# A change to a kernel

A Trainium2 kernel in raw Bass. Each change is traced through the code before it is run; then its result is given, and at the end why.

## The inputs

From the reference program:

~~~python
kernel_name = 'mk_seq_preln_d2_jaxref_r8_1a0a92'
~~~

The reference program's inputs, by name, type and shape:

~~~text
L0_attn_hidden_states: float32 [8, 512, 128]
L0_attn_w_q: float32 [32, 128]
L0_attn_w_k: float32 [32, 128]
L0_attn_w_v: float32 [32, 128]
L0_attn_w_o: float32 [128, 32]
L0_attn_gate: float32 [1]
L0_attn_memory: float32 [32, 32]
L0_attn_memory_norm: float32 [32]
L0_ffn_router_w: float32 [160, 128]
L0_ffn_expert_bias: float32 [160]
L0_ffn_w_gate: float32 [160, 64, 128]
L0_ffn_w_down: float32 [160, 128, 64]
L0_ffn_w_gate_shared: float32 [64, 128]
L0_ffn_w_down_shared: float32 [128, 64]
L1_attn_Wq: float32 [128, 128]
L1_attn_bq: float32 [128]
L1_attn_Wk: float32 [128, 128]
L1_attn_bk: float32 [128]
L1_attn_Wv: float32 [128, 128]
L1_attn_bv: float32 [128]
L1_attn_Wo: float32 [128, 128]
L1_attn_bo: float32 [128]
L1_ffn_w_freq_real: float32 [128, 128]
L1_ffn_w_freq_imag: float32 [128, 128]
L1_ffn_bias: float32 [128]
~~~

## The kernel

This version passes the check below. Parts that the changes do not touch are left out, as marked.

~~~python
from contextlib import ExitStack
import numpy as np
import concourse.bass as bass
# ... lines 4 to 9 stand in the diff
NB, SEQ, H = 8, 512, 128
P = 128
NT = SEQ // P
DM = 32
NE, INTER = 160, 64
NP = NE // 2
NJ = NP + 1
GE = 32
NG = NE // GE
PPG = GE // 2
NH, HD = 16, 8
HALF = 64
WIN = P + 2 * HALF
NU = NT * NH // 2
LN_EPS, EPS, GATE_EPS = 1e-5, 1e-6, 1e-9
# ... lines 25 to 35 stand in the diff
        out[name] = (at, at + width)
        at += width
# ... lines 38 to 44 stand in the diff
CAUSAL, NUM, TCOMB, OPROJ = QKV0 + 4, QKV0 + 6, QKV0 + 8, QKV0 + 9
LN2_B, T2, ROUTER = OPROJ + 2, OPROJ + 3, OPROJ + 4
TOPK, GATES, CT = ROUTER + 1, ROUTER + 3, 79
# ... lines 48 to 54 left out
def window(t):
    lo, hi = max(0, P * t - HALF), min(SEQ, P * t + P + HALF)
    return lo, hi, lo - (P * t - HALF)
def chunk(t, c):
    if t == 0 and c == 0:
        return HALF, HALF
# ... lines 61 to 67 stand in the diff
        def sem(name):
            return ctx.enter_context(nc.semaphore(name))
        zp = ctx.enter_context(nc.psum_tensor("zp", [P, 2, SEQ], F32))
        gp = ctx.enter_context(nc.psum_tensor("gp", [P, 2, SEQ], F32))
        yp = ctx.enter_context(nc.psum_tensor("yp", [P, SEQ], F32))
        side = ctx.enter_context(nc.psum_tensor("side", [P, 3, SEQ], F32))
        pa = sb("pa", [P, WIDTH_A])
        pb = sb("pb", [P, WIDTH_B])
        pc = sb("pc", [P, PPG * P + P], BF16)
        a = {n: pa[:, lo:hi] for n, (lo, hi) in COL_A.items()}
# ... lines 78 to 96 stand in the diff
        ve = [sb(f"ve{n}", [P, NT]) for n in range(4)]
        rstd = [sb(f"rstd{n}", [P, NT]) for n in range(4)]
        xh01, xh23 = sb("xh01", [P, NT, P]), sb("xh23", [P, NT, P])
# ... lines 100 to 102 left out
        xT = sb("xT", [P, SEQ])
        x1T = x3T = xT
        low, sg = sb("low", [DM, 2, SEQ]), sb("sg", [DM, 2, SEQ])
# ... lines 106 to 113 stand in the diff
        lg, key, rep, ex = (sb(n, [P, NT, NE]) for n in ("lg", "key", "rep", "ex"))
        sel = rep
        ex1 = prob = wt = cw = ex
        r1 = lg
# ... lines 118 to 125 stand in the diff
        mn = sb("mn", [P, 2, 2])
        pT = sb("pT", [P, 2, 4, P])
        rd = sb("rd", [P, NH])
        cx = sb("cx", [P, NT, P])
        cxT = sb("cxT", [P, SEQ])
# ... lines 131 to 157 stand in the diff
        @block.sync
        def _(sp):
            def load_x(b):
                sp.wait_ge(s_x1, b)
                sp.dma_start(xin[:, :, :], xv[b]).then_inc(s_x, 16)
# ... lines 163 to 174 stand in the diff
                if before:
                    sp.wait_ge(s_o, i)
                    sp.dma_start(ov[i - 1], osb[:, :, :]).then_inc(s_out, 16)
            def epilogue():
                sp.wait_ge(s_o, NB)
                sp.dma_start(ov[NB - 1], osb[:, :, :]).then_inc(s_out, 16)
                sp.wait_ge(s_out, 16 * NB)
            run_batches(sp, lambda: None, iteration, epilogue)
        @block.tensor
        def _(pe):
            def transposes(bank, src):
                for t in range(NT):
# ... lines 187 to 200 stand in the diff
                pe.wait_ge(s_cT, 3 * b)
                if before:
                    pe.wait_ge(s_cx, NT * (b - 1))
                transposes(2, lambda t: xh[0][:, t, :]).then_inc(f_T1, 1)
            def l0_qkv(b, before):
                pe.wait_ge(s_x1T, b + 1)
                if before:
                    pe.wait_ge(s_x4T, b - 1)
                    pe.wait_ge(s_o, b - 1)
# ... lines 210 to 252 left out
            def l0_router(b):
                pe.wait_ge(s_x2T, b + 1)
# ... lines 255 to 258 left out
            def l0_cT(b):
                pe.wait_ge(s_parts, b + 1)
                pe.wait_ge(s_lg, b + 1)
                for g in range(NG):
                    bank = side[:, g // 2, :].bitcast(BF16)
# ... lines 264 to 267 left out
                    if g % 2 or g == NG - 1:
                        last.then_inc(f_cT, 1)
            def l1_Ty(b, gates):
                pe.wait_ge(s_ysb, b + 1)
                pe.wait_ge(s_cT, 3 * gates)
                if isinstance(b, int) and b == NB - 1:
                    pe.wait_ge(s_o, b)
                transposes(0, lambda t: ysb[:, t * P:(t + 1) * P]).then_inc(f_Ty, 1)
# ... lines 276 to 312 stand in the diff
                    for cc in ((1, 0) if t == 0 else (0, 1)):
                        col, rows = chunk(t, cc)
                        last = pe.transpose(side[0:rows, 1, (2 * k + cc) * P:(2 * k + cc + 1) * P],
                                            pr[:, w % 2, k, col:col + rows], a["ident"])
                last.then_inc(f_pT, 1)
# ... lines 318 to 329 stand in the diff
                                         va[0:rows, t + cc, h, :], start=(cc == 0), stop=(cc == 1))
                if hp == NH // 2 - 1:
                    last.then_inc(f_pv, 1)
            def l1_Tctx(b):
                pe.wait_ge(s_cx, NT * b + NT)
                pe.wait_ge(s_sm, NU * b + NU)
                transposes(0, lambda t: cx[:, t, :]).then_inc(f_Tctx, 1)
# ... lines 337 to 340 left out
            def l1_proj(b):
                pe.wait_ge(s_cxT, b + 1)
                pe.wait_ge(s_pT, NU * b + NU)
                project(f_proj, cxT, c["wo"])
            def l1_T4(b):
                pe.wait_ge(s_xh[3], b + 1)
                transposes(0, lambda t: xh[3][:, t, :]).then_inc(f_T4, 1)
            def l1_ffn(b):
# ... lines 349 to 387 stand in the diff
                if 0 <= w - 1 < NU:
                    turn_probs(b, w - 1)
# ... lines 390 to 399 left out
            def linear(b, s, before):
# ... lines 401 to 412 left out
                if s == T2:
                    l0_T2(b)
                if s == ROUTER:
                    l0_router(b)
# ... lines 417 to 426 stand in the diff
                    if before:
# ... lines 428 to 435 stand in the diff
                setup()
                pe.wait_ge(s_memn, 1)
                pe.wait_ge(s_ones, 2)
                for s in range(NJ):
                    linear(0, s, False)
                pe.wait_ge(s_wds, 1)
            def epilogue():
                for s in range(NJ):
# ... lines 444 to 446 left out
        def _(act):
            def setup():
                act.wait_ge(s_a, 16)
                act.activation(sg_gate[:, 0:1], a["gate"], ACT.Exp, scale=-1.0).then_inc(s_gate, 1)
                act.wait_ge(s_f1, 1)
                act.activation(rT[:, :, :], side[:, 1:3, 0:P], ACT.Copy).then_inc(s_rT, 1)
                act.wait_ge(s_f2, 1)
                act.activation(ffn[:, :], side[:, 1, 0:P], ACT.Copy, scale=1.0 / H).then_inc(s_ffnw, 1)
            def out_of_psum(dst, bank, full, value, done):
                act.wait_ge(full, value)
                act.activation(dst, side[:, bank, :], ACT.Copy).then_inc(done, 1)
            def linear(b, s):
                if s == T1:
                    out_of_psum(x1T[:, :], 2, f_T1, b + 1, s_x1T)
                if s == QKV0:
                    act.wait_ge(f_v0, b + 1)
                    act.activation(va0[:, :, 0:DM], side[:, 2, 0:NT * DM].rearrange("p (t e) -> p t e", t=NT),
                                   ACT.Copy).then_inc(s_v0, 1)
# ... lines 465 to 467 left out
                if s == CAUSAL:
                    for bank, kt in enumerate((0, 1, 2)):
                        act.wait_ge(s_ATd, 4 * b + (1, 2, 4)[bank])
                        act.activation(AT[:, at_cols[kt] + P:at_cols[kt + 1]],
                                       side[:, bank, P:SEQ - kt * P], ACT.Copy).then_inc(s_ATc, 1)
                if s == TCOMB:
                    act.wait_ge(f_Tcomb, b + 1)
# ... lines 475 to 480 stand in the diff
                if s == CT:
                    act.wait_ge(s_cTc, b)
                    for k in range(3):
                        act.wait_ge(f_cT, 3 * b + k + 1)
                        n = 2 if k < 2 else 1
                        act.activation(cTn[0:3 * GE, 2 * k:2 * k + n, :].rearrange("p g t -> p (g t)"),
                                       side[0:3 * GE, k, :].bitcast(BF16)[:, 0:n * SEQ], ACT.Copy).then_inc(s_cT, 1)
            def banded(b, s):
# ... lines 489 to 497 stand in the diff
                    probs(b, w - 1)
                if s == POST:
                    out_of_psum(cxT[:, :], 0, f_Tctx, b + 1, s_cxT)
                if s == T4:
                    out_of_psum(x4T[:, :], 0, f_T4, b + 1, s_x4T)
            def exps(b, w):
                lo, hi, off = window(w // (NH // 2))
# ... lines 505 to 509 left out
            def probs(b, w):
                t = w // (NH // 2)
                act.wait_ge(f_pT, NU * b + w + 1)
                src = side[:, 1, :].rearrange("p (k q) -> p k q", k=4)
                if 0 < t < NT - 1:
                    act.activation(pT[:, w % 2, :, :], src, ACT.Copy).then_inc(s_pT, 1)
                    return
                for cc in range(2):
# ... lines 518 to 537 stand in the diff
                        act.activation(x1c[:, :, :], x1n[:, :, :], ACT.Copy).then_inc(s_x1c, 1)
                    if before:
# ... lines 540 to 552 stand in the diff
        @block.vector
        def _(dve):
# ... lines 555 to 557 left out
            def setup():
                dve.memset(va0[:, :, DM:DM + 1], 1.0).then_inc(s_ones, 1)
                dve.memset(va[:, :, :, HD:HD + 1], 1.0).then_inc(s_ones, 1)
                dve.wait_ge(s_a, 16)
                dve.wait_ge(s_gate, 1)
                link(dve.tensor_scalar(sg_gate[:, 1:2], sg_gate[:, 0:1], 1.0, None, ALU.add))
                link(dve.reciprocal(sg_gate[:, 2:3], sg_gate[:, 1:2]))
                link(dve.tensor_scalar(sg_gate[:, 3:4], sg_gate[:, 2:3], -1.0, 1.0, ALU.mult, ALU.add))
                link(dve.tensor_reduce(flag[:, 0:1], a["normrow"], AX.X, ALU.add))
                link(dve.tensor_scalar(flag[:, 1:2], flag[:, 0:1], EPS, None, ALU.is_ge))
# ... lines 568 to 576 stand in the diff
                for t in range(NT):
                    last = dve.bn_aggr(mv[n][:, t, :], stats[n][:, t, :])
                last.then_inc(s_var[n], 1)
            def norm_apply(n, src, b):
                dve.wait_ge(s_rstd[n], b + 1)
                for t in range(NT):
                    last = dve.tensor_scalar(xh[n][:, t, :], src[:, t, :], mv[n][:, t, 0:1], rstd[n][:, t:t + 1],
                                             ALU.subtract, ALU.mult)
# ... lines 585 to 587 left out
            def linear(b, s):
# ... lines 589 to 596 left out
                if s == QKV0 + 2:
                    dve.wait_ge(s_elu, b + 1)
                    dve.scalar_tensor_tensor(sg[:, :, :], side[0:DM, 0:2, :], 0.0, elu[:, :, :], ALU.max,
                                             ALU.add).then_inc(s_sg, 1)
                if s == CAUSAL:
                    for bank, kt in ((0, 0), (1, 1), (2, 2), (2, 3)):
                        dve.wait_ge(f_AT, 3 * b + bank + 1)
                        at = 2 * P if kt == 3 else 0
                        dve.tensor_tensor(AT[:, at_cols[kt]:at_cols[kt] + P], side[:, bank, at:at + P], a["causal"],
                                          ALU.mult).then_inc(s_ATd, 1)
                if s == NUM:
# ... lines 608 to 612 left out
                    for dst, lo in ((cmA, 0), (cmB, NT)):
                        link(dve.tensor_tensor(dst[:, :, :], v[:, lo:lo + NT, 0:DM],
                                               rc[:, lo:lo + NT].unsqueeze(2).to_broadcast([P, NT, DM]), ALU.mult),
                             wait=(lo == NT))
                    dve.tensor_tensor(comb[:, :, :], cmA[:, :, :], cmB[:, :, :], ALU.add).then_inc(s_comb, 1)
                if s == OPROJ:
                    dve.wait_ge(f_oproj, b + 1)
                    dve.wait_ge(s_x1c, b)
                    dve.tensor_tensor(x1n[:, :, :], tiles(side[:, 2, :]), xin[:, :, :], ALU.add).then_inc(s_x1, 1)
                    dve.wait_ge(s_x1, b + 1)
# ... lines 623 to 628 stand in the diff
                                      a["ebias"].unsqueeze(1).to_broadcast([P, 2, 2 * NE]), ALU.add).then_inc(s_lg, 1)
                    dve.wait_ge(s_lg, b + 1)
                    link(dve.tensor_scalar(key[:, :, :], lg[:, :, :], SAT, -87.0, ALU.min, ALU.max))
                if s == TOPK:
                    for t in range(NT):
                        link(dve.max(top[:, t, :], key[:, t, :]), wait=(t == NT - 1))
                    for t in range(NT):
                        link(dve.match_replace(rep[:, t, :], top[:, t, :], key[:, t, :], -BIG), wait=(t == NT - 1))
                if s == TOPK + 1:
                    dve.wait_ge(s_ex, b + 1)
                    dve.tensor_scalar(ex1[:, :, :], ex[:, :, :], 1.0, None, ALU.add)
                    link(dve.tensor_tensor(sel[:, :, :], rep[:, :, :], key[:, :, :], ALU.not_equal))
                    dve.reciprocal(prob[:, :, :], ex1[:, :, :]).then_inc(s_prob, 1)
                if s == GATES:
                    dve.wait_ge(s_wt, b + 1)
# ... lines 644 to 650 stand in the diff
                    dve.wait_ge(f_Ty, b + 1)
                    dve.wait_ge(s_x1c, b + 1)
                    dve.tensor_tensor(x2[:, :, :], tiles(side[:, 0, :]), x1c[:, :, :], ALU.add).then_inc(s_x2, 1)
                    dve.wait_ge(s_x2, b + 1)
# ... lines 655 to 674 stand in the diff
                    t = (w - 2) // (NH // 2)
                    dve.wait_ge(f_pv, NT * b + t + 1)
                    v = side[:, 2, 0:NH * (HD + 1)].rearrange("p (h e) -> p h e", h=NH)
                    link(dve.reciprocal(rd[:, :].unsqueeze(2), v[:, :, HD:HD + 1]))
                    dve.tensor_tensor(cx[:, t, :].rearrange("p (h e) -> p h e", h=NH), v[:, :, 0:HD],
                                      rd[:, :].unsqueeze(2).to_broadcast([P, NH, HD]), ALU.mult).then_inc(s_cx, 1)
                if s == PROJ:
                    dve.wait_ge(f_proj, b + 1)
                    dve.wait_ge(s_x2b, b + 1)
                    dve.tensor_tensor(x3[:, :, :], tiles(side[:, 1, :]), x2b[:, :, :], ALU.add).then_inc(s_x3, 1)
                    dve.wait_ge(s_x3, b + 1)
# ... lines 686 to 688 left out
                if s == FFN:
                    dve.wait_ge(f_ffn, b + 1)
                    dve.wait_ge(s_x3b, b + 1)
                    dve.tensor_tensor(osb[:, :, :], tiles(side[:, 1, :]), x3b[:, :, :], ALU.add).then_inc(s_o, 1)
            def values(m, bank, at):
                lo, hi = chunk_tokens(m)
                n = hi - lo
                return dve.tensor_tensor(va[0:n, m, :, 0:HD],
                                         side[0:n, bank, at:at + P].rearrange("p (h e) -> p h e", h=NH),
                                         c["bv"][0:n].rearrange("p (h e) -> p h e", h=NH), ALU.add)
# ... lines 699 to 702 left out
            def masked(b, w):
                lo, hi, off = window(w // (NH // 2))
                n = hi - lo
# ... lines 706 to 720 stand in the diff
                        dve.wait_ge(s_cT, 3 * i + 3)
                        dve.wait_ge(s_g, NP * i)
                        dve.tensor_copy(cTc[0:3 * GE, :, :], cTn[0:3 * GE, :, :]).then_inc(s_cTc, 1)
# ... lines 724 to 737 stand in the diff
                    if after and s < NJ:
                        linear(i + 1, s)
                if before:
                    dve.wait_ge(s_out, 16 * i)
            def prologue():
                setup()
                for s in range(NJ):
                    linear(0, s)
                late_setup()
            def epilogue():
                for s in range(NJ):
                    if 0 <= s - UNITS < NU:
                        wait_scores(NB - 1, s - UNITS)
# ... lines 751 to 753 left out
        def _(pool):
# ... lines 755 to 759 left out
            def linear(b, s):
# ... lines 761 to 764 left out
                if s == TOPK + 1:
                    pool.wait_ge(s_prob, b + 1)
                    pool.tensor_tensor(wt[:, :, :], prob[:, :, :], sel[:, :, :], ALU.mult).then_inc(s_wt, 1)
                if s == GATES:
                    pool.wait_ge(s_sc, b + 1)
# ... lines 770 to 779 left out
                    pool.tensor_tensor(parts[:, :, :, 2, :], grouped(r1), parts[:, :, :, 1, :],
                                       ALU.subtract).then_inc(s_parts, 1)
            def banded(b, s):
                bias = lambda n: c[n].unsqueeze(1).to_broadcast([P, NT, P])
                if s == Y_BACK:
                    inverse_root(2, b)
                    pool.tensor_tensor(x2b[:, :, :], x2[:, :, :], bias("bo"), ALU.add).then_inc(s_x2b, 1)
                if s == PROJ:
# ... lines 788 to 797 stand in the diff
                for s in range(NJ):
                    linear(0, s)
                pool.wait_ge(s_b, 16)
            def epilogue():
                for s in range(NJ):
                    banded(NB - 1, s)
            run_batches(pool, prologue, iteration, epilogue)
def packed(pack, parts):
    cols, width = columns(pack)
    out = np.zeros((P, width), np.float32)
# ... lines 808 to 818 stand in the diff
        spread[row, for_expert * INTER:(for_expert + 1) * INTER] = 1.0
# ... lines 820 to 827 stand in the diff
           L0_attn_memory_norm, L0_ffn_router_w, L0_ffn_expert_bias, L0_ffn_w_gate, L0_ffn_w_down,
           L0_ffn_w_gate_shared, L0_ffn_w_down_shared, L1_attn_Wq, L1_attn_bq, L1_attn_Wk, L1_attn_bk, L1_attn_Wv,
           L1_attn_bv, L1_attn_Wo, L1_attn_bo, L1_ffn_w_freq_real, L1_ffn_w_freq_imag, L1_ffn_bias):
# ... lines 831 to 833 left out
    const, spread = shape_constants()
    rows = lambda v, n=P: np.broadcast_to(np.asarray(v)[None, :], (n, np.asarray(v).shape[0]))
    T = lambda v: np.asarray(v).T
    col = lambda v: np.asarray(v)[:, None]
    bias2 = np.concatenate([np.asarray(L0_ffn_expert_bias)] * 2)
    in_a = packed(PACK_A, {
# ... lines 840 to 856 stand in the diff
    build(nc, *aps, out)
    r = run_bass_kernel_spmd(nc, [arrays], core_ids=[0])
    return r.results[0]["out_y"]
~~~

## The check

Each version is built for the chip and then run in the instruction-level simulator with its race detector on. The run must end, and the outputs must be finite and agree with the reference within bounds. A version can fail by a data race, a semaphore race, a deadlock, NaN or inf, wrong values, a read of memory that it has not written, or a refusal by the build. The simulator fills memory that was never written with NaN and refuses most reads of bytes that still belong to an earlier tile.

## Change 1, to the kernel above

~~~diff
--- before.py
+++ after.py
@@ -4,6 +4,7 @@
 from concourse import mybir
 F32 = mybir.dt.float32
 BF16 = mybir.dt.bfloat16
+F16 = mybir.dt.float16
 ALU = mybir.AluOpType
 ACT = mybir.ActivationFunctionType
 AX = mybir.AxisListType
@@ -25,11 +26,14 @@
 ROUTED_SCALE = 2.5
 SAT = 16.64
 BIG = 1e30
+WS = 16.0
+CH = 8
+NCH = NP // CH
 PACK_A = [("ident", P), ("wq0", DM), ("wk0", DM), ("wv0", DM), ("causal", P), ("router", NE), ("ebias", 2 * NE),
           ("gate", 1), ("mhalf", NT), ("eps", NT), ("wo0", P), ("mem", DM), ("norm", 1), ("normrow", DM)]
-PACK_B = [("wq", P), ("wk", P), ("wv", P), ("wo", P), ("band", WIN), ("bv", P), ("bo", P), ("fbias", P), ("bq", 1),
-          ("bk", 1), ("headmask", 4), ("cos", P), ("sin", P), ("nsin", P), ("fr", P), ("fi", P), ("wgs", INTER),
-          ("wds", P)]
+PACK_B = [("wqk", 8 * P), ("wv", P), ("wo", P), ("band", WIN), ("bv", P), ("bo", P), ("fbias", P), ("bqk", 8),
+          ("rest", 2), ("wgs", INTER), ("wds", P)]
+PACK_D = [("cos", P), ("sin", P), ("nsin", P), ("fr", P), ("fi", P)]
 def columns(pack):
     at, out = 0, {}
     for name, width in pack:
@@ -38,7 +42,8 @@
     return out, at
 COL_A, WIDTH_A = columns(PACK_A)
 COL_B, WIDTH_B = columns(PACK_B)
-Y_BACK, LN3_B, T3, QKV, V4, UNITS = 0, 2, 3, 4, 6, 7
+COL_D, WIDTH_D = columns(PACK_D)
+Y_BACK, LN3_B, T3, QKV, UNITS = 0, 2, 3, 4, 9
 POST = UNITS + NU + 3
 PROJ, LN4_B, T4, FFN = POST + 1, POST + 3, POST + 4, POST + 5
 LN1_A, LN1_B, T1, QKV0 = POST, POST + 2, POST + 3, POST + 6
@@ -61,7 +66,10 @@
     return c * P, HALF if (t == NT - 1 and c == 1) else P
 def chunk_tokens(m):
     return max(0, P * m - HALF), min(SEQ, P * m + HALF)
-def build(nc, x, pack_a, pack_b, pack_c, w_up, w_down, out):
+def heads(w):
+    hp = w % (NH // 2)
+    return [(4 * g + hp % 4, g, hp % 4) for g in (2 * (hp // 4), 2 * (hp // 4) + 1)]
+def build(nc, x, pack_a, pack_b, pack_c, pack_d, w_up, w_down, out):
     with ExitStack() as ctx:
         def sb(name, shape, dt=F32):
             return ctx.enter_context(nc.sbuf_tensor(name, shape, dt))
@@ -78,19 +86,20 @@
         c = {n: pb[:, lo:hi] for n, (lo, hi) in COL_B.items()}
         spread = pc[:, 0:PPG * P]
         identb = pc[:, PPG * P:]
-        wup = sb("wup", [P, NE * INTER])
-        wdn = sb("wdn", [P, NP, P])
+        wup = sb("wup", [P, 2, NP, P], F16)
+        wdn = sb("wdn", [P, 2, NP, P], F16)
+        wgs, wds = sb("wgs", [P, 2, INTER], F16), sb("wds", [INTER, 2, P], F16)
         sg_gate = sb("sg_gate", [P, 4])
         flag = sb("flag", [P, 2])
         memn = sb("memn", [DM, DM + 1])
-        wds = sb("wds", [INTER, P])
+        bqk_rest = sb("bqk_rest", [P, 8])
         rT = sb("rT", [P, 2, P])
         ffn = sb("ffn", [P, P])
-        x2Tn, x2Tc = sb("x2Tn", [P, SEQ]), sb("x2Tc", [P, SEQ])
+        x2Tn = sb("x2Tn", [P, SEQ])
+        x2Sn, x2Sc = sb("x2Sn", [P, 2, SEQ], F16), sb("x2Sc", [P, 2, SEQ], F16)
         cTn, cTc = sb("cTn", [P, NG, SEQ], BF16), sb("cTc", [P, NG, SEQ], BF16)
-        tb = sb("tb", [P, 2, SEQ])
-        ub = sb("ub", [P, 3, SEQ])
-        hb = sb("hb", [P, 3, SEQ])
+        tb = sb("tb", [P, 4, SEQ])
+        hh = sb("hh", [P, 3, 2, SEQ], F16)
         ysb = sb("ysb", [P, SEQ])
         stats = [sb(f"stats{n}", [P, NT, 6]) for n in range(4)]
         mv = [sb(f"mv{n}", [P, NT, 2]) for n in range(4)]
@@ -106,8 +115,9 @@
         elu = low
         va0 = sb("va0", [P, NT, DM + 1])
         at_cols = [0, SEQ, SEQ + 3 * P, SEQ + 5 * P, SEQ + 6 * P]
-        qm = sb("qm", [P, 4, SEQ])
-        AT = qm[:, :, :].rearrange("p a b -> p (a b)")
+        qk = sb("qk", [P, 8, SEQ], F16)
+        qt = sb("qt", [P, 2, SEQ], F16)
+        AT = qk[:, :, :].rearrange("p a b -> p (a b)").bitcast(F32)
         dn, rc = sb("dn", [P, 8]), sb("rc", [P, 8])
         cmA, cmB, comb = sb("cmA", [P, NT, DM]), sb("cmB", [P, NT, DM]), sb("comb", [P, NT, DM])
         cbT = sb("cbT", [DM, SEQ])
@@ -118,8 +128,9 @@
         top = sb("top", [P, NT, 8])
         tot = sb("tot", [P, 4, NT])
         parts = sb("parts", [P, NT, NG, 3, GE], BF16)
-        x2, x2b, x3, x3b = (sb(n, [P, NT, P]) for n in ("x2", "x2b", "x3", "x3b"))
-        kT = sb("kT", [P, SEQ])
+        rows = sb("rows", [P, 4, NT, P])
+        x2, x2b, x3, x3b = (rows[:, k] for k in range(4))
+        stage = rows[:, :, :, :].rearrange("p (s a) t e -> p s (a t e)", s=2)
         va = sb("va", [P, NT + 1, NH, HD + 1])
         sm = sb("sm", [P, 2, 2, WIN])
         pr = sm
@@ -131,27 +142,35 @@
         x4T = cxT
         osb = sb("osb", [P, NT, P])
         s_a, s_b, s_c, s_x, s_out = sem("s_a"), sem("s_b"), sem("s_c"), sem("s_x"), sem("s_out")
-        s_w = [sem(f"s_w{g}") for g in range(NG)]
+        s_d = sem("s_d")
+        s_w = [sem(f"s_w{k}") for k in range(2)]
+        s_wr, s_wl = sem("s_wr"), sem("s_wl")
         s_gate, s_memn, s_rT, s_wds = sem("s_gate"), sem("s_memn"), sem("s_rT"), sem("s_wds")
         s_f1, s_f2, s_ffnw, s_ones = sem("s_f1"), sem("s_f2"), sem("s_ffnw"), sem("s_ones")
         s_z, s_t, s_u, s_g, s_h, s_y = (sem(n) for n in ("s_z", "s_t", "s_u", "s_g", "s_h", "s_y"))
+        s_hr, s_hl = sem("s_hr"), sem("s_hl")
+        s_x2r, s_x2S = sem("s_x2r"), sem("s_x2S")
+        f_qk, s_qt, s_qk = sem("f_qk"), sem("s_qt"), sem("s_qk")
+        s_wgr = sem("s_wgr")
         s_ysb, s_x2Tc, s_cTc, s_x1c = sem("s_ysb"), sem("s_x2Tc"), sem("s_cTc"), sem("s_x1c")
         s_var = [sem(f"s_var{n}") for n in range(4)]
         s_rstd = [sem(f"s_rstd{n}") for n in range(4)]
         s_xh = [sem(f"s_xh{n}") for n in range(4)]
         (f_T1, f_qk0, f_v0, f_num, f_Tcomb, f_oproj, f_T2, f_router, f_cT) = (
             sem(n) for n in ("f_T1", "f_qk0", "f_v0", "f_num", "f_Tcomb", "f_oproj", "f_T2", "f_router", "f_cT"))
-        (f_Ty, f_T3, f_q, f_k, f_v, f_v4, f_Tctx, f_proj, f_T4, f_ffn) = (
-            sem(n) for n in ("f_Ty", "f_T3", "f_q", "f_k", "f_v", "f_v4", "f_Tctx", "f_proj", "f_T4", "f_ffn"))
+        (f_Ty, f_T3, f_v, f_v4, f_Tctx, f_proj, f_T4, f_ffn) = (
+            sem(n) for n in ("f_Ty", "f_T3", "f_v", "f_v4", "f_Tctx", "f_proj", "f_T4", "f_ffn"))
         (s_x1T, s_low, s_elu, s_sg, s_v0, s_comb, s_cbT, s_x1, s_x2T, s_lg, s_ex, s_prob, s_wt, s_sc,
          s_parts) = (sem(n) for n in (
              "s_x1T", "s_low", "s_elu", "s_sg", "s_v0", "s_comb", "s_cbT", "s_x1", "s_x2T", "s_lg", "s_ex",
              "s_prob", "s_wt", "s_sc", "s_parts"))
-        (s_x2, s_x2b, s_x3T, s_qm, s_kT, s_v, s_v4, s_cxT, s_x3, s_x3b, s_x4T, s_o) = (sem(n) for n in (
-            "s_x2", "s_x2b", "s_x3T", "s_qm", "s_kT", "s_v", "s_v4", "s_cxT", "s_x3", "s_x3b", "s_x4T", "s_o"))
+        (s_x2, s_x2b, s_x3T, s_v, s_v4, s_cxT, s_x3, s_x3b, s_x4T, s_o) = (sem(n) for n in (
+            "s_x2", "s_x2b", "s_x3T", "s_v", "s_v4", "s_cxT", "s_x3", "s_x3b", "s_x4T", "s_o"))
         f_AT, s_ATd, s_ATc, s_cT = sem("f_AT"), sem("s_ATd"), sem("s_ATc"), sem("s_cT")
         f_sc, s_sm, s_pr, f_pT, s_pT = sem("f_sc"), sem("s_sm"), sem("s_pr"), sem("f_pT"), sem("s_pT")
         f_pv, s_cx = sem("f_pv"), sem("s_cx")
+        pd = qk[:, :, :].rearrange("p a b -> p (a b)").bitcast(F32)[:, 0:WIDTH_D]
+        d = {n: pd[:, lo:hi] for n, (lo, hi) in COL_D.items()}
         xv = x.rearrange("b (t p) h -> b p t h", p=P)
         ov = out.rearrange("b (t p) h -> b p t h", p=P)
         block = ctx.enter_context(nc.Block())
@@ -163,12 +182,13 @@
             load_x(0)
             sp.dma_start(pa[:, :], pack_a).then_inc(s_a, 16)
             sp.dma_start(pc[:, :], pack_c).then_inc(s_c, 16)
-            for g in range(NG):
-                sp.dma_start(wup[:, g * GE * INTER:(g + 1) * GE * INTER],
-                             w_up[:, g * GE * INTER:(g + 1) * GE * INTER]).then_inc(s_w[g], 16)
-                sp.dma_start(wdn[:, g * PPG:(g + 1) * PPG, :], w_down[:, g * PPG:(g + 1) * PPG, :]).then_inc(s_w[g], 16)
-                if g == 0:
-                    sp.dma_start(pb[:, :], pack_b).then_inc(s_b, 16)
+            sp.dma_start(pd, pack_d).then_inc(s_d, 16)
+            sp.dma_start(pb[:, :], pack_b).then_inc(s_b, 16)
+            for n in range(2 * NCH):
+                k, src = n // 2, (w_up, w_down)[n % 2]
+                if n >= 2:
+                    sp.wait_ge(s_wl, n - 1)
+                sp.dma_start(stage[:, n % 2, :], src[:, k * CH * P:(k + 1) * CH * P]).then_inc(s_w[n % 2], 16)
             def iteration(i, before, after):
                 if after:
                     load_x(i + 1)
@@ -187,14 +207,14 @@
                     last = pe.transpose(side[:, bank, t * P:(t + 1) * P], src(t), a["ident"])
                 return last
             def setup():
-                pe.wait_ge(s_b, 16)
+                pe.wait_ge(s_d, 16)
                 for k, (p1, p2, s2) in enumerate((("fr", "fi", "sin"), ("fi", "fr", "nsin"))):
-                    pe.matmul(side[:, 1 + k, 0:P], c[p1], c["cos"], start=True, stop=False)
-                    last = pe.matmul(side[:, 1 + k, 0:P], c[p2], c[s2], start=False, stop=True)
+                    pe.matmul(side[:, 1 + k, 0:P], d[p1], d["cos"], start=True, stop=False)
+                    last = pe.matmul(side[:, 1 + k, 0:P], d[p2], d[s2], start=False, stop=True)
                 last.then_inc(s_f1, 1)
                 pe.wait_ge(s_rT, 1)
-                pe.matmul(side[:, 1, 0:P], rT[:, 0, :], c["cos"], start=True, stop=False)
-                pe.matmul(side[:, 1, 0:P], rT[:, 1, :], c["nsin"], start=False, stop=True).then_inc(s_f2, 1)
+                pe.matmul(side[:, 1, 0:P], rT[:, 0, :], d["cos"], start=True, stop=False)
+                pe.matmul(side[:, 1, 0:P], rT[:, 1, :], d["nsin"], start=False, stop=True).then_inc(s_f2, 1)
                 pe.wait_ge(s_ffnw, 1)
             def l0_T1(b, before):
                 pe.wait_ge(s_xh[0], b + 1)
@@ -276,37 +296,41 @@
             def l1_T3(b):
                 pe.wait_ge(s_xh[2], b + 1)
                 transposes(1, lambda t: xh[2][:, t, :]).then_inc(f_T3, 1)
-            def l1_qkv(b):
-                pe.wait_ge(s_x3T, b + 1)
-                pe.matmul(side[:, 0, :], c["wq"], x3T[:, :], start=True, stop=True).then_inc(f_q, 1)
-                pe.matmul(side[:, 2, :], c["wk"], x3T[:, :], start=True, stop=True).then_inc(f_k, 1)
+            def l1_qk(b, n):
+                if n == 0:
+                    pe.wait_ge(s_x3T, b + 1)
+                for m, bank in ((2 * n, 0), (2 * n + 1, 2)):
+                    if n > 0:
+                        pe.wait_ge(s_qk, 8 * b + m - 1)
+                    pe.matmul(side[:, bank, :], c["wqk"][:, m * P:(m + 1) * P], x3T[:, :],
+                              start=True, stop=True).then_inc(f_qk, 1)
+            def l1_v(b):
                 for m in range(NT):
                     lo, hi = chunk_tokens(m)
                     last = pe.matmul(side[0:hi - lo, 1, m * P:(m + 1) * P], x3T[:, lo:hi], c["wv"],
                                      start=True, stop=True)
                 last.then_inc(f_v, 1)
             def l1_v4(b):
-                pe.wait_ge(s_kT, b + 1)
+                pe.wait_ge(s_v, b + 1)
                 lo, hi = chunk_tokens(NT)
-                pe.matmul(side[0:hi - lo, 2, 0:P], x3T[:, lo:hi], c["wv"], start=True, stop=True).then_inc(f_v4, 1)
+                pe.matmul(side[0:hi - lo, 1, 0:P], x3T[:, lo:hi], c["wv"], start=True, stop=True).then_inc(f_v4, 1)
             def scores(b, w):
-                t, hp = w // (NH // 2), w % (NH // 2)
+                t = w // (NH // 2)
                 lo, hi, off = window(t)
                 if w == 0:
-                    pe.wait_ge(s_qm, b + 1)
+                    pe.wait_ge(s_qk, 8 * b + 8)
                 else:
                     pe.wait_ge(s_sm, NU * b + w)
-                for k in range(2):
-                    r, j = (2 * hp + k) // 4, (2 * hp + k) % 4
+                for k, (_, g, r) in enumerate(heads(w)):
                     last = pe.matmul(side[:, 0, k * WIN + off:k * WIN + off + hi - lo],
-                                     qm[32 * r:32 * r + 32, j, t * P:(t + 1) * P], kT[32 * r:32 * r + 32, lo:hi],
+                                     qk[32 * r:32 * r + 32, g, t * P:(t + 1) * P], qk[32 * r:32 * r + 32, 4 + g, lo:hi],
                                      start=True, stop=True)
                 last.then_inc(f_sc, 1)
             def turn_probs(b, w):
                 t = w // (NH // 2)
                 pe.wait_ge(s_pr, NU * b + w + 1)
                 if w == 0:
-                    pe.wait_ge(s_v, b + 1)
+                    pe.wait_ge(s_v4, b + 1)
                 else:
                     pe.wait_ge(s_pT, NU * b + w)
                 for k in range(2):
@@ -318,12 +342,9 @@
             def context(b, w):
                 t, hp = w // (NH // 2), w % (NH // 2)
                 pe.wait_ge(s_pT, NU * b + w + 1)
-                if w == 0:
-                    pe.wait_ge(s_v4, b + 1)
-                elif hp == 0:
+                if hp == 0 and t > 0:
                     pe.wait_ge(s_cx, NT * b + t)
-                for k in range(2):
-                    h = 2 * hp + k
+                for k, (h, _, _) in enumerate(heads(w)):
                     for cc in range(2):
                         _, rows = chunk(t, cc)
                         last = pe.matmul(side[:, 2, h * (HD + 1):(h + 1) * (HD + 1)], pT[0:rows, w % 2, 2 * k + cc, :],
@@ -349,39 +370,40 @@
                 pe.wait_ge(s_x4T, b + 1)
                 pe.wait_ge(s_x3, b + 1)
                 project(f_ffn, x4T, ffn[:, :])
+            def three_passes(acc, w, v, start, stop):
+                pe.matmul(acc, w(0), v(0), start=start, stop=False)
+                pe.matmul(acc, w(0), v(1), start=False, stop=False)
+                return pe.matmul(acc, w(1), v(0), start=False, stop=stop)
             def up(i, j):
                 if j == 0:
                     pe.wait_ge(s_x2Tc, i + 1)
                 pe.wait_ge(s_u, NJ * i + max(0, j - 1))
-                if j < NP:
-                    pe.matmul(zp[:, j % 2, :], wup[:, j * P:(j + 1) * P], x2Tc[:, :], start=True, stop=True).then_inc(s_z, 1)
-                else:
-                    pe.matmul(zp[0:INTER, j % 2, :], c["wgs"], x2Tc[:, :], start=True, stop=True).then_inc(s_z, 1)
+                n, w = (P, lambda k: wup[:, k, j, :]) if j < NP else (INTER, lambda k: wgs[:, k, :])
+                three_passes(zp[0:n, j % 2, :], w, lambda k: x2Sc[:, k, :], True, True).then_inc(s_z, 1)
             def gates(i, j):
                 if j == 0:
                     pe.wait_ge(s_cTc, i + 1)
-                pe.wait_ge(s_h, NP * i + max(0, j - 1))
+                pe.wait_ge(s_h, NJ * i + max(0, j - 1))
                 g, u = j // PPG, j % PPG
                 pe.matmul(gp[:, j % 2, :], spread[0:3 * GE, u * P:(u + 1) * P], cTc[0:3 * GE, g, :],
                           start=True, stop=True).then_inc(s_g, 1)
             def down(i, j):
                 if j == 0:
                     pe.wait_ge(s_ysb, i)
-                if j < NP:
-                    pe.wait_ge(s_h, NP * i + j + 1)
-                    pe.matmul(yp[:, :], wdn[:, j, :], hb[:, j % 3, :], start=(j == 0), stop=False).then_inc(s_y, 1)
-                else:
-                    pe.wait_ge(s_u, NJ * i + j + 1)
-                    pe.matmul(yp[:, :], wds[:, :], ub[0:INTER, j % 3, :], start=False, stop=True).then_inc(s_y, 1)
+                pe.wait_ge(s_hl, NJ * i + j + 1)
+                n, w = (P, lambda k: wdn[:, k, j, :]) if j < NP else (INTER, lambda k: wds[:, k, :])
+                three_passes(yp[:, :], w, lambda k: hh[0:n, j % 3, k, :], j == 0, j == NP).then_inc(s_y, 1)
             def banded(b, s, g):
                 w = s - UNITS
                 if s == Y_BACK:
                     l1_Ty(b, g)
                 if s == T3:
                     l1_T3(b)
+                if QKV <= s < QKV + 4:
+                    l1_qk(b, s - QKV)
                 if s == QKV:
-                    l1_qkv(b)
-                if s == V4:
+                    l1_v(b)
+                if s == QKV + 2:
                     l1_v4(b)
                 if 0 <= w < NU:
                     scores(b, w)
@@ -417,10 +439,10 @@
                 if s == CT:
                     l0_cT(b)
             def iteration(i, before, after):
-                for s in range(NJ + 2):
+                for s in range(NJ + 3):
                     if s < NJ:
-                        if s % PPG == 0 and isinstance(i, int) and i == 0 and s < NP:
-                            pe.wait_ge(s_w[s // PPG], 32)
+                        if not before and s % CH == 0 and s < NP:
+                            pe.wait_ge(s_wl, 2 * (s // CH) + 2)
                         up(i, s)
                     if s < NP:
                         gates(i, s)
@@ -428,8 +450,8 @@
                         banded(i - 1, s, i + 1)
                     if after:
                         linear(i + 1, s, before)
-                    if s >= 2:
-                        down(i, s - 2)
+                    if s >= 3:
+                        down(i, s - 3)
             def prologue():
                 pe.wait_ge(s_a, 16)
                 pe.wait_ge(s_c, 16)
@@ -475,6 +497,9 @@
                     act.activation(cbT[:, :], side[0:DM, 1, :], ACT.Copy).then_inc(s_cbT, 1)
                 if s == T2:
                     out_of_psum(x2Tn[:, :], 0, f_T2, b + 1, s_x2T)
+                    act.wait_ge(s_x2T, b + 1)
+                    act.wait_ge(s_x2Tc, b)
+                    act.activation(x2Sn[:, 0, :], x2Tn[:, :], ACT.Copy).then_inc(s_x2r, 1)
                 if s == TOPK:
                     act.wait_ge(s_lg, b + 1)
                     act.activation(ex[:, :, :], lg[:, :, :], ACT.Exp, scale=-1.0).then_inc(s_ex, 1)
@@ -489,9 +514,12 @@
                 w = s - UNITS
                 if s == T3:
                     out_of_psum(x3T[:, :], 1, f_T3, b + 1, s_x3T)
-                if s == QKV:
-                    act.wait_ge(f_k, b + 1)
-                    act.activation(kT[:, :], side[:, 2, :], ACT.Identity, bias=c["bk"]).then_inc(s_kT, 1)
+                if QKV <= s < QKV + 4:
+                    for m, bank in ((2 * (s - QKV), 0), (2 * (s - QKV) + 1, 2)):
+                        act.wait_ge(f_qk, 8 * b + m + 1)
+                        act.wait_ge(s_qk, 8 * b + m - 1) if m >= 2 else None
+                        act.activation(qt[:, m % 2, :], side[:, bank, :], ACT.Identity, scale=c["rest"][:, m // 4:m // 4 + 1],
+                                       bias=bqk_rest[:, m:m + 1]).then_inc(s_qt, 1)
                 if 0 <= w < NU:
                     exps(b, w)
                 if 0 <= w - 1 < NU:
@@ -518,20 +546,31 @@
                     _, rows = chunk(t, cc)
                     last = act.activation(pT[0:rows, w % 2, cc::2, :], src[0:rows, cc::2, :], ACT.Copy)
                 last.then_inc(s_pT, 1)
+            def rounded(i, j):
+                n = P if j < NP else INTER
+                act.wait_ge(s_h, NJ * i + j + 1)
+                act.wait_ge(s_y, NJ * i + max(0, j - 2))
+                act.activation(hh[0:n, j % 3, 0, :], tb[0:n, j % 4, :], ACT.Copy).then_inc(s_hr, 1)
             def iteration(i, before, after):
-                for s in range(NJ):
+                for s in range(NJ + 2):
                     if s == 0:
                         if before:
                             act.wait_ge(s_z, NJ * i)
-                        act.wait_ge(s_x2T, i + 1)
-                        act.activation(x2Tc[:, :], x2Tn[:, :], ACT.Copy).then_inc(s_x2Tc, 1)
-                        if before:
-                            act.wait_ge(s_y, NJ * i)
-                            act.activation(ysb[:, :], yp[:, :], ACT.Copy).then_inc(s_ysb, 1)
-                    n = P if s < NP else INTER
-                    act.wait_ge(s_z, NJ * i + s + 1)
-                    act.wait_ge(s_u, NJ * i + max(0, s - 1))
-                    act.activation(tb[0:n, s % 2, :], zp[0:n, s % 2, :], ACT.Tanh, scale=0.5).then_inc(s_t, 1)
+                        act.wait_ge(s_x2S, i + 1)
+                        act.activation(x2Sc[:, :, :], x2Sn[:, :, :], ACT.Copy).then_inc(s_x2Tc, 1)
+                    if s < NJ:
+                        n = P if s < NP else INTER
+                        act.wait_ge(s_z, NJ * i + s + 1)
+                        if s >= 4 or before:
+                            act.wait_ge(s_hl, NJ * i + s - 3 if s >= 4 else NJ * i)
+                        act.activation(tb[0:n, s % 4, :], zp[0:n, s % 2, :], ACT.Tanh, scale=0.5 / WS).then_inc(s_t, 1)
+                    if s >= 2:
+                        rounded(i, s - 2)
+                    if s == 2 and before:
+                        act.wait_ge(s_y, NJ * i)
+                        act.activation(ysb[:, :], yp[:, :], ACT.Copy, scale=1.0 / WS).then_inc(s_ysb, 1)
+                    if s >= NJ:
+                        continue
                     if s == Y_BACK + 1:
                         act.wait_ge(s_x2, i)
                         act.wait_ge(s_x1, i + 1)
@@ -540,13 +579,23 @@
                         banded(i - 1, s)
                     if after:
                         linear(i + 1, s)
+            def round_weights():
+                for n in range(2 * NCH):
+                    k, dst = n // 2, (wup, wdn)[n % 2]
+                    act.wait_ge(s_w[n % 2], 16 * (n // 2 + 1))
+                    act.activation(dst[:, 0, k * CH:(k + 1) * CH, :], stage[:, n % 2, :].rearrange(
+                        "p (j e) -> p j e", j=CH), ACT.Copy, scale=WS).then_inc(s_wr, 1)
             def prologue():
                 setup()
+                act.wait_ge(s_b, 16)
+                act.activation(wgs[:, 0, :], c["wgs"], ACT.Copy, scale=WS)
+                act.activation(wds[:, 0, :], c["wds"][0:INTER], ACT.Copy, scale=WS).then_inc(s_wgr, 1)
                 for s in range(NJ):
                     linear(0, s)
+                round_weights()
             def epilogue():
                 act.wait_ge(s_y, NJ * NB)
-                act.activation(ysb[:, :], yp[:, :], ACT.Copy).then_inc(s_ysb, 1)
+                act.activation(ysb[:, :], yp[:, :], ACT.Copy, scale=1.0 / WS).then_inc(s_ysb, 1)
                 for s in range(NJ):
                     banded(NB - 1, s)
             run_batches(act, prologue, iteration, epilogue)
@@ -568,9 +617,21 @@
                 link(dve.tensor_scalar(memn[:, 0:DM], a["mem"][0:DM], sg_gate[0:DM, 2:3], flag[0:DM, 1:2],
                                        ALU.mult, ALU.mult))
                 dve.tensor_copy(memn[:, DM:DM + 1], a["norm"][0:DM]).then_inc(s_memn, 1)
+            def rest(dst, src):
+                return dve.scalar_tensor_tensor(dst(1), src, WS, dst(0), ALU.mult, ALU.subtract)
             def late_setup():
                 dve.wait_ge(s_b, 16)
-                dve.tensor_scalar(wds[:, :], c["wds"][0:INTER], 0.5, None, ALU.mult).then_inc(s_wds, 1)
+                for k in range(2):
+                    last = dve.tensor_scalar(bqk_rest[:, 4 * k:4 * k + 4], c["bqk"][:, 4 * k:4 * k + 4],
+                                             c["rest"][:, k:k + 1], None, ALU.mult)
+                dve.wait_ge(s_wgr, 1)
+                rest(lambda k: wgs[:, k, :], c["wgs"])
+                rest(lambda k: wds[:, k, :], c["wds"][0:INTER]).then_inc(s_wds, 1)
+                for n in range(2 * NCH):
+                    k, dst = n // 2, (wup, wdn)[n % 2]
+                    dve.wait_ge(s_wr, n + 1)
+                    rest(lambda q: dst[:, q, k * CH:(k + 1) * CH, :],
+                         stage[:, n % 2, :].rearrange("p (j e) -> p j e", j=CH)).then_inc(s_wl, 1)
             def norm_stats(n, src, b):
                 for t in range(NT):
                     link(dve.bn_stats(stats[n][:, t, :], src[:, t, :]), wait=(t == NT - 1))
@@ -623,6 +684,9 @@
                     norm_stats(1, x1n, b)
                 if s == LN2_B:
                     norm_apply(1, x1n, b)
+                if s == T2 + 1:
+                    dve.wait_ge(s_x2r, b + 1)
+                    dve.tensor_tensor(x2Sn[:, 1, :], x2Tn[:, :], x2Sn[:, 0, :], ALU.subtract).then_inc(s_x2S, 1)
                 if s == ROUTER:
                     dve.wait_ge(f_router, b + 1)
                     dve.tensor_tensor(lg[:, :, :].rearrange("p (u v) e -> p u (v e)", u=2), side[:, 1:3, 0:2 * NE],
@@ -644,7 +708,7 @@
                     link(dve.tensor_reduce(tot[:, 0, :], wt[:, :, :], AX.X, ALU.add))
                     link(dve.tensor_scalar(tot[:, 1, :], tot[:, 0, :], GATE_EPS, None, ALU.add))
                     link(dve.reciprocal(tot[:, 2, :], tot[:, 1, :]))
-                    dve.tensor_scalar(tot[:, 3, :], tot[:, 2, :], ROUTED_SCALE / 2, None, ALU.mult).then_inc(s_sc, 1)
+                    dve.tensor_scalar(tot[:, 3, :], tot[:, 2, :], ROUTED_SCALE / 2 / WS, None, ALU.mult).then_inc(s_sc, 1)
             def banded(b, s):
                 w = s - UNITS
                 if s == Y_BACK:
@@ -655,20 +719,19 @@
                     norm_stats(2, x2, b)
                 if s == LN3_B:
                     norm_apply(2, x2, b)
-                if s == QKV:
-                    dve.wait_ge(f_q, b + 1)
-                    for j in range(4):
-                        last = dve.tensor_scalar(qm[:, j, :], side[:, 0, :], c["bq"], c["headmask"][:, j:j + 1],
-                                                 ALU.add, ALU.mult)
-                    last.then_inc(s_qm, 1)
+                if QKV <= s < QKV + 4:
+                    for m, bank in ((2 * (s - QKV), 0), (2 * (s - QKV) + 1, 2)):
+                        dve.wait_ge(s_qt, 8 * b + m + 1)
+                        dve.scalar_tensor_tensor(qk[:, m, :], side[:, bank, :], c["bqk"][:, m:m + 1], qt[:, m % 2, :],
+                                                 ALU.add, ALU.subtract).then_inc(s_qk, 1)
                 if s == QKV + 1:
                     dve.wait_ge(f_v, b + 1)
                     for m in range(NT):
                         last = values(m, 1, m * P)
                     last.then_inc(s_v, 1)
-                if s == V4:
+                if s == QKV + 3:
                     dve.wait_ge(f_v4, b + 1)
-                    values(NT, 2, 0).then_inc(s_v4, 1)
+                    values(NT, 1, 0).then_inc(s_v4, 1)
                 if 0 <= w < NU:
                     masked(b, w)
                 if w >= 2 and (w - 2) % (NH // 2) == NH // 2 - 1 and w - 2 < NU:
@@ -706,15 +769,17 @@
                 for k in range(2):
                     last = dve.tensor_tensor_reduce(sm[:, w % 2, k, off:off + n],
                                                     side[:, 0, k * WIN + off:k * WIN + off + n],
-                                                    c["band"][:, off:off + n], 1.0, 3e38, ALU.add, ALU.min,
+                                                    c["band"][:, off:off + n], -1.0 / HD ** 0.5, 3e38, ALU.add, ALU.min,
                                                     mn[:, w % 2, k:k + 1])
                 last.then_inc(s_sm, 1)
             def gated(i, j):
-                dve.wait_ge(s_g, NP * i + j + 1)
                 dve.wait_ge(s_u, NJ * i + j + 1)
-                if j >= 3:
-                    dve.wait_ge(s_y, NJ * i + j - 2)
-                dve.tensor_tensor(hb[:, j % 3, :], gp[:, j % 2, :], ub[:, j % 3, :], ALU.mult).then_inc(s_h, 1)
+                if j < NP:
+                    dve.wait_ge(s_g, NP * i + j + 1)
+                    dve.tensor_tensor(tb[:, j % 4, :], gp[:, j % 2, :], tb[:, j % 4, :], ALU.mult).then_inc(s_h, 1)
+                else:
+                    dve.tensor_scalar(tb[0:INTER, j % 4, :], tb[0:INTER, j % 4, :], 0.5 / WS, None,
+                                      ALU.mult).then_inc(s_h, 1)
             def iteration(i, before, after):
                 for s in range(NJ + 1):
                     if s == 0:
@@ -724,14 +789,11 @@
                     if s < NJ:
                         n = P if s < NP else INTER
                         dve.wait_ge(s_t, NJ * i + s + 1)
-                        if s == 0:
-                            dve.wait_ge(s_y, NJ * i)
-                        dve.wait_ge(s_h, NP * i + max(0, s - 2))
-                        dve.scalar_tensor_tensor(ub[0:n, s % 3, :], tb[0:n, s % 2, :], 1.0, zp[0:n, s % 2, :],
+                        dve.scalar_tensor_tensor(tb[0:n, s % 4, :], tb[0:n, s % 4, :], 1.0, zp[0:n, s % 2, :],
                                                  ALU.add, ALU.mult).then_inc(s_u, 1)
                     if before and 0 <= s - UNITS < NU:
                         wait_scores(i - 1, s - UNITS)
-                    if 1 <= s <= NP:
+                    if s >= 1:
                         gated(i, s - 1)
                     if before and s < NJ:
                         banded(i - 1, s)
@@ -788,10 +850,17 @@
                     inverse_root(3, b)
                     pool.tensor_tensor(x3b[:, :, :], x3[:, :, :], bias("fbias"), ALU.add).then_inc(s_x3b, 1)
             def iteration(i, before, after):
-                for s in range(NJ):
-                    if before:
+                for s in range(NJ + 2):
+                    if s >= 2:
+                        j = s - 2
+                        n = P if j < NP else INTER
+                        pool.wait_ge(s_y, NJ * i + max(0, j - 2))
+                        pool.wait_ge(s_hr, NJ * i + j + 1)
+                        pool.tensor_tensor(hh[0:n, j % 3, 1, :], tb[0:n, j % 4, :], hh[0:n, j % 3, 0, :],
+                                           ALU.subtract).then_inc(s_hl, 1)
+                    if before and s < NJ:
                         banded(i - 1, s)
-                    if after:
+                    if after and s < NJ:
                         linear(i + 1, s)
             def prologue():
                 pool.wait_ge(s_a, 16)
@@ -808,11 +877,18 @@
     for name, (lo, hi) in cols.items():
         out[:parts[name].shape[0], lo:hi] = parts[name]
     return out
+def stacked(q, k):
+    out = np.zeros((q.shape[0], 2, NH, 32), np.float32)
+    for n, v in enumerate((q, k)):
+        for copy in range(3):
+            out[:, n, :, copy * HD:(copy + 1) * HD] = v.reshape(-1, NH, HD)
+    return out.reshape(q.shape[0], 8 * P)
 def shape_constants():
     k = np.arange(P)
     angle = 2 * np.pi * ((k[:, None] * k[None, :]) % P) / P
     col = np.arange(WIN)
     part = (k % 32) // HD
+    rest = np.stack([part == 2, part == 1], axis=1)
     spread = np.zeros((P, PPG * P), np.float32)
     for row in range(3 * GE):
         for_expert = row % GE
@@ -820,8 +896,8 @@
     return {
         "ident": np.eye(P), "causal": (k[None, :] >= k[:, None]).astype(np.float32), "mhalf": np.full((P, NT), -0.5),
         "eps": np.full((P, NT), LN_EPS),
-        "band": np.where((col[None, :] >= k[:, None]) & (col[None, :] <= k[:, None] + 2 * HALF), 0.0, BIG),
-        "headmask": np.where(part[:, None] == np.arange(4)[None, :], -1.0 / np.sqrt(HD), 0.0),
+        "band": np.where((col[None, :] >= k[:, None]) & (col[None, :] <= k[:, None] + 2 * HALF), 0.0, -BIG),
+        "rest": rest.astype(np.float32),
         "cos": np.cos(angle), "sin": np.sin(angle), "nsin": -np.sin(angle),
     }, spread
 def kernel(L0_attn_hidden_states, L0_attn_w_q, L0_attn_w_k, L0_attn_w_v, L0_attn_w_o, L0_attn_gate, L0_attn_memory,
@@ -840,17 +916,19 @@
         **const, "wq0": T(L0_attn_w_q), "wk0": T(L0_attn_w_k), "wv0": T(L0_attn_w_v), "router": T(L0_ffn_router_w),
         "ebias": rows(bias2), "gate": rows(L0_attn_gate), "wo0": T(L0_attn_w_o), "mem": np.asarray(L0_attn_memory),
         "norm": col(L0_attn_memory_norm), "normrow": rows(L0_attn_memory_norm)})
+    wqk, bqk = stacked(T(L1_attn_Wq), T(L1_attn_Wk)), stacked(rows(L1_attn_bq, 1), rows(L1_attn_bk, 1))
     in_b = packed(PACK_B, {
-        **const, "wq": T(L1_attn_Wq), "wk": T(L1_attn_Wk), "wv": T(L1_attn_Wv), "wo": T(L1_attn_Wo),
-        "bv": rows(L1_attn_bv), "bo": rows(L1_attn_bo), "fbias": rows(L1_ffn_bias), "bq": col(L1_attn_bq),
-        "bk": col(L1_attn_bk), "fr": np.asarray(L1_ffn_w_freq_real), "fi": np.asarray(L1_ffn_w_freq_imag),
+        **const, "wqk": wqk, "bqk": bqk.reshape(8, P).T, "wv": T(L1_attn_Wv), "wo": T(L1_attn_Wo),
+        "bv": rows(L1_attn_bv), "bo": rows(L1_attn_bo), "fbias": rows(L1_ffn_bias),
         "wgs": T(L0_ffn_w_gate_shared), "wds": T(L0_ffn_w_down_shared)})
+    in_d = packed(PACK_D, {
+        **const, "fr": np.asarray(L1_ffn_w_freq_real), "fi": np.asarray(L1_ffn_w_freq_imag)})
     in_c = np.concatenate([spread, np.eye(P, dtype=np.float32)], axis=1).astype(ml_dtypes.bfloat16)
     up = np.ascontiguousarray(np.asarray(L0_ffn_w_gate).transpose(2, 0, 1).reshape(H, NE * INTER))
     down = np.ascontiguousarray(
-        np.asarray(L0_ffn_w_down).reshape(NP, 2, H, INTER).transpose(1, 3, 0, 2).reshape(P, NP, H))
+        np.asarray(L0_ffn_w_down).reshape(NP, 2, H, INTER).transpose(1, 3, 0, 2).reshape(P, NP * H))
     nc = bacc.Bacc("TRN2", target_bir_lowering=False, num_devices=1)
-    arrays = {"in_x": np.ascontiguousarray(L0_attn_hidden_states), "in_a": in_a, "in_b": in_b, "in_c": in_c,
+    arrays = {"in_x": np.ascontiguousarray(L0_attn_hidden_states), "in_a": in_a, "in_b": in_b, "in_c": in_c, "in_d": in_d,
               "in_up": up, "in_down": down}
     aps = [nc.dram_tensor(n, v.shape, mybir.dt.from_np(v.dtype), kind="ExternalInput").ap() for n, v in arrays.items()]
     out = nc.dram_tensor("out_y", (NB, SEQ, H), F32, kind="ExternalOutput").ap()
~~~

### Trace

1. The hunks in order.
 - F16, WS=16, CH=8 and NCH=10 are added. PACK_B is regrouped, and PACK_D holds the cosine tables.
 - Slots become `Y_BACK, LN3_B, T3, QKV, UNITS = 0, 2, 3, 4, 9`. POST=44, QKV0=50, T2=62, ROUTER=63.
 - `heads(w)` gives a head pair that shares one row group.
 - wup, wdn, wgs and wds become fp16 hi/lo. x2Sn and x2Sc are new. tb has 4 slots, hh replaces ub and hb, and qk and qt replace qm and kT.
 - `rows` backs x2..x3b and also `stage`. pd aliases qk.
 - New semaphores: s_d, s_wr, s_wl, s_hr, s_hl, s_x2r, s_x2S, f_qk, s_qt, s_qk, s_wgr.
 - SP loads chunks of 1024 columns through two stages.
 - PE: setup reads d, l1_qk has four steps, v4 moves to bank 1, up and down take three passes, down lags by 3.
 - ACT: x2S copy, qt, `rounded`, ysb copy moved from s==0 to s==2, weight rounding.
 - DVE: the rests, in-place tb, `gated` for all NJ tiles. Pool: low halves of hh.
 - Host packing follows.

2. Space. wup is 2*80*128*2 = 40960 bytes, as before. wdn, wgs plus wds, and qk also change little. tb+ub+hb was 16384 bytes; tb+hh is 8192+6144 = 14336. x2Sn+x2Sc is 4096 against x2Tc's 2048. pb grows from 1990 to 2122 columns, 528 bytes. Growth is small.

3. Staging. The stage holds 2 x 1024 floats per partition; CH*P = 1024. Load n=2 waits `s_wl, 1`, so chunk 0's rest is finished. ACT waits 16*(n//2+1) on s_w[n%2]: n=0 needs 16, n=2 needs 32, n=19 needs 160. DVE waits s_wr n+1. Each stage semaphore has one DMA in flight, so its counts cannot mix. PE at s=0 waits s_wl 2, and at s=72 it waits 20, the final total. x2 writes come only in iteration 1, behind those waits.

4. pd over qk. PACK_D is 640 floats (2560 bytes) out of 8192. AT's first columns overlap it. Does AT get written while PE still reads pd? DVE's write waits f_AT, which PE increments after its setup matmuls, and matmuls complete in program order. ACT's AT copies wait on s_ATd. Closed.

5. Scores. Each head has 32 rows: q copies hi, hi, lo and k copies hi, lo, hi, through `rest` = part==2 and part==1. qt is either 0 or fp16(q), so qk is hi or the remainder. The product is hh+hl+lh. Stacked column h*32 is group h//4, row h%4, which matches `4 * g + hp % 4`. Both matmuls of a unit use the same row group r, and the next unit waits s_sm, so different row tiles never meet in bank 0.

6. Banks for QKV. m=2 waits s_qk 8b+1 (bank 0 of m=0 read), m=3 waits 8b+2, m=7 waits 8b+6. ACT's qt slot for m=2 waits 8b+1. v4 in bank 1 waits s_v; turn_probs waits s_v4 before it reuses bank 1; context in bank 2 comes after scores' s_qk 8b+8. No open overlap.

7. Scaling. zp is 16z and tanh takes 0.5/16. u = (t+1)*16z = 32 silu. The gates carry 2.5/32 and the shared tile gets 0.5/16. wdn carries 16, and ysb divides by 16. The mask is (s-BIG)*(-1/sqrt 8), a large positive value, the same sign convention as the old negated q. Values agree.

8. Ring counts. tb[s%4]: at s=4 ACT waits s_hl NJ*i+1, so tile 0 is finished. hh[j%3]: at j=3 both writers wait s_y NJ*i+1, so down(0) is done. gp: gates(2) waits s_h NJ*i+1. These hold. At batch 0, PE step 3 runs up(3), then down(0) needs s_hl 1. ACT's step 2 (tanh(2), then rounded(0)) needs only s_z 3, already issued. The first batch advances.

9. The moved ysb copy. Who needs it, and at which step? In PE's iteration i with `before`, step 0 issues `up(i, 0)`, `gates(i, 0)`, then `banded(i - 1, 0, i + 1)`. There `if s == Y_BACK: l1_Ty(b, g)` with Y_BACK = 0, and l1_Ty begins with `pe.wait_ge(s_ysb, b + 1)`. For i=1, b=0, it needs s_ysb >= 1.

10. Producers of s_ysb: the ACT copy under `if s == 2 and before`, and the epilogue. The epilogue lies behind all iterations. At i=0 `before` is false, so s_ysb is 0 when iteration 1 starts.

11. ACT at i=1. Step 0 waits s_z 81 and s_x2S 2, copies x2Sc, then waits s_z 82 for tanh(0), which PE's `up(1, 0)` supplies. Step 1 does `act.wait_ge(s_z, NJ * i + s + 1)`, that is 83. It comes from `up(1, 1)`, which stands in PE's step 1, behind l1_Ty of step 0. ACT never reaches step 2.

12. Could another path release one side? PE is stopped at the s_ysb wait on its own in-order stream; up(1,1) is issued only afterwards. The only pulling ahead the TensorE page allows is of LDWEIGHTS, not a MATMUL past a wait. s_z is incremented only in `up`. DVE at banded(0, 0) waits f_Ty, which l1_Ty gives, so it stops too. The old ACT code copied ysb within s == 0, before the first tanh; the move removed that. yp's readiness is not the obstacle: s_y reaches 81 after iteration 0's down(80) at PE step 83.

13. Even with up(1,1) available, ACT step 1 also has `act.wait_ge(s_x2, i)` at Y_BACK+1. x2 needs f_Ty, which needs s_ysb, which ACT increments at step 2. This is a second cycle, within ACT's own order.

14. Remaining places. x2Sn is overwritten at T2 after s_x2Tc b. hh's low half follows s_hr. bqk_rest is written before s_wl counts that PE waits for, ahead of f_qk. Nothing there fails earlier. ACT's QKV wait written as a conditional expression is ordinary Python. Parts of run_batches are left out; even so, the cycle needs only one iteration with `before` true.

15. Weighing. The arithmetic, rings and staging hold by the lines traced. The cycle PE(l1_Ty waits s_ysb) -> ACT(step 1 waits s_z 83 and s_x2) -> PE(up(1,1) behind l1_Ty) holds on every schedule. The forecast is a hang at the start of the second batch.

Verdict before the run: it deadlocks (chance of passing: 3 in 100).

### Result

The version deadlocked.

~~~text
DeadlockException: Deadlock detected!
simulate(): machine quiescent with 6 timeline(s) still parked — deadlock:
  Core 0: PE waits for ACT, ACT waits for PE.
  The program has branches, so an instruction said to be still to come may never run.
  Core 0: PE is stuck at I-1136 (RegisterAlu, just before kernel.py:207): s_ysb (Sem132) is 0 and must be >= 1. ACT I-5245 (Activation, kernel.py:571) would add 1, but comes 9 instructions after I-5231, where ACT is stuck; 2 more instructions would add to it.
  Core 0: ACT is stuck at I-5231 (EventSemaphore, just before kernel.py:566): s_z (Sem118) is 82 and must be >= 83. PE I-1130 (Matmult, kernel.py:376) adds 1 on each pass of its loop, and PE is stuck in that loop at I-1136; 161 more instructions would add to it.
  Core 0: DVE is stuck at I-7783 (EventSemaphore, just before kernel.py:717): f_Ty (Sem157) is 0 and must be >= 1. PE I-1141 (Matmult, kernel.py:207) would add 1, but comes 4 instructions after I-1136, where PE is stuck; 2 more instructions would add to it.
  Core 0: PL is stuck at I-10020 (TensorTensor, kernel.py:819): s_var2 (Sem138) is 0 and must be >= 1. DVE I-7794 (BNStatsAggregate, kernel.py:639) would add 1, but comes 10 instructions after I-7783, where DVE is stuck; 2 more instructions would add to it.
  Core 0: SP is stuck at I-10741 (FusedRegOps, just before kernel.py:197): s_o (Sem189) is 0 and must be >= 1. DVE I-8545 (TensorTensor, kernel.py:755) would add 1, but comes 471 instructions after I-7783, where DVE is stuck; 2 more instructions would add to it.
~~~

## Trying a fix

Steps 9 to 13 found this: PE is stuck with `s_ysb` 0 (needs 1), ACT with `s_z` 82 (needs 83). The repair must supply the `ysb` copy within ACT's step 0; moving only `Y_BACK` would leave `down(i, 0)` dependent on later slots.

~~~diff
--- before.py
+++ after.py
@@ -567,5 +567,5 @@
                     if s >= 2:
                         rounded(i, s - 2)
-                    if s == 2 and before:
+                    if s == 0 and before:
                         act.wait_ge(s_y, NJ * i)
                         act.activation(ysb[:, :], yp[:, :], ACT.Copy, scale=1.0 / WS).then_inc(s_ysb, 1)
~~~

At step 0 the copy needs `s_y` at `NJ * i`. `down(80)` supplies it, fed by ACT's `rounded(80)` and Pool's low half, both in the previous iteration. `l1_Ty` then proceeds, releasing `up(1, 1)` and `s_x2`. Buffer ownership still follows `s_ysb` and `s_y`. The remaining risk lies in the never-executed banded stages: their fp16 query and key remainders, bank handoffs, aliases and mask scale. Their printed counts close, so a pass is likely. Chance of passing: 80 in 100.

The patched version passed the check.

The patched version passed, though it was not run on a chip. The patch cures the cycle and gives up only the copy's two-step delay.

"must supply the `ysb` copy within ACT's step 0" is too strong: the top of step 1, ahead of the `s_z` wait, would also serve. A move of `Y_BACK` alone to 1 would fail, but not through `down(i, 0)`: ACT's step 2 would wait for `up(1, 2)`, which PE issues behind `l1_Ty`.

## Why change 1 failed

The deciding rule is in the code and the message: two in-order streams each wait for an increment that stands behind the other's wait. Before the change, ACT copied `ysb` inside step 0, ahead of the first tanh, so its copy needed nothing that PE issued after `l1_Ty`. The semaphores of a chip would block in the same way.

The trace in hindsight. The forecast of a hang was right, and steps 9 to 11 decided it. Step 8 is false in "needs only s_z 3": `rounded(0)` also waits for `s_h` 1 (`NJ * i + j + 1`), which DVE's `gated(0, 0)` gives. The first batch still advances, as the message confirms by reaching iteration 1.

Step 13's second cycle is real in the code. The patched version lacks it, with the copy at step 0 and the `s_x2` wait still at step 1. Its pass supports the arithmetic and rings of steps 3 to 8 in the simulator. The order of iterations rested on `run_batches`, left out.

To carry over. When a change moves an instruction that signals another engine to a later step of its loop, compare that step with the one in which the other engine waits for the signal. Check whether any wait ahead of the moved instruction needs, directly or through a third engine, an instruction that the other engine issues only after its own wait.
